# A change to a kernel

A Trainium2 kernel in raw Bass. Each change is traced through the code before it is run; then its result is given, and at the end why.

## The inputs

From the reference program:

~~~python
kernel_name = 'mk_perceiver_d2_seqx_r2_5acb4f'
~~~

The reference program's inputs, by name, type and shape:

~~~text
x: float32 [32, 32, 512]
ctx_1024: float32 [32, 257, 512]
L0_xattn_Wq: float32 [512, 512]
L0_xattn_bq: float32 [512]
L0_xattn_Wk: float32 [512, 512]
L0_xattn_bk: float32 [512]
L0_xattn_Wv: float32 [512, 512]
L0_xattn_bv: float32 [512]
L0_xattn_Wo: float32 [512, 512]
L0_xattn_bo: float32 [512]
L0_attn_Wq: float32 [512, 512]
L0_attn_Wk: float32 [512, 512]
L0_attn_Wv: float32 [512, 512]
L0_attn_gate_w: float32 [512, 512]
L0_attn_gate_b: float32 [512]
L0_attn_p_w: float32 [512, 512]
L0_attn_p_b: float32 [512]
L0_attn_out_w: float32 [512, 512]
L0_attn_out_b: float32 [512]
L0_attn_clock_w: float32 [512, 16]
L0_attn_clock_b: float32 [16]
L0_attn_ln1_g: float32 [512]
L0_attn_ln1_b: float32 [512]
L0_attn_ln2_g: float32 [512]
L0_attn_ln2_b: float32 [512]
L0_attn_mlp_w1: float32 [512, 2048]
L0_attn_mlp_b1: float32 [2048]
L0_attn_mlp_w2: float32 [2048, 512]
L0_attn_mlp_b2: float32 [512]
L0_ffn_Wg: float32 [512, 2048]
L0_ffn_bg: float32 [2048]
L0_ffn_Wu: float32 [512, 2048]
L0_ffn_bu: float32 [2048]
L0_ffn_Wd: float32 [2048, 512]
L0_ffn_bd: float32 [512]
L0_ffn_Wq: float32 [512, 512]
L0_ffn_keys: float32 [4, 64, 2, 64]
L0_ffn_down_embed: float32 [2048, 512]
L0_ffn_up_embed: float32 [2048, 512]
L1_xattn_ln_g: float32 [512]
L1_xattn_ln_b: float32 [512]
L1_xattn_Wq: float32 [512, 1024]
L1_xattn_Wkv: float32 [512, 2048]
L1_xattn_Wm: float32 [512, 1024]
L1_xattn_Wo: float32 [1024, 512]
L1_xattn_bo: float32 [512]
L1_attn_A: float32 [128]
L1_attn_Wb: float32 [512, 128]
L1_attn_bb: float32 [128]
L1_attn_Wc: float32 [128, 512]
L1_attn_bc: float32 [512]
L1_attn_Wd: float32 [512, 512]
L1_attn_bd: float32 [512]
L1_attn_Wdelta: float32 [512, 128]
L1_attn_bdelta: float32 [128]
L1_ffn_fast_b: float32 [16, 16]
L1_ffn_w_fc: float32 [2048, 512]
L1_ffn_w_proj: float32 [512, 2048]
L1_ffn_u: float32 [2048, 16]
L1_ffn_v: float32 [16, 512]
L1_ffn_gate: float32 []
~~~

## The kernel

This version passes the check below. Parts that the changes do not touch are left out, as marked.

~~~python
import numpy as np
import concourse.bass as bass
from concourse import mybir
from contextlib import ExitStack
B, L, D = 32, 32, 512
N = B * L
M = 257
KT_ = D // 128
TT = N // 128
C2 = N // 512
F = 2048
NQ = F // 512
TOPK = int(2 * np.log(L))
NKEYS, NEXP, PH = 64, 2048, 4
# ... lines 15 to 61 left out
TABLE_AT, at = {}, 0
# ... lines 63 to 71 left out
COLUMN_AT, at = {}, 0
# ... lines 73 to 76 left out
def perceiver(nc, dram, out):
# ... lines 78 to 83 left out
    with ctx:
# ... lines 85 to 90 left out
        def tab(name, rows=128):
            a, n = TABLE_AT[name]
            return consts[0:rows, a:a + n]
# ... lines 94 to 96 left out
        XT = sb("XT", [128, 4, N])
# ... lines 98 to 101 left out
        last_high, last_low = sb("last_high", [128, 4, 32], f32r), sb("last_low", [128, 4, 32], f32r)
        last_raw = tab("rot").rearrange("p (k b) -> p k b", k=4)
        PIECES = 8
        with ExitStack() as until_last:
            def shared(name, shape):
                return until_last.enter_context(nc.sbuf_tensor(name, shape, f32))
            Y = shared("Y", [128, 4, N])
            XN = shared("XN", [128, 4, N])
            H = shared("H", [128, 2, 4, N])
# ... lines 111 to 117 left out
        with ExitStack() as until_last:
            def part(name, shape):
                return until_last.enter_context(nc.sbuf_tensor(name, shape, f32r))
            y_low = part("y_low", [128, 4, N])
            y_high = part("y_high", [128, 4, N])
# ... lines 123 to 127 left out
        with ExitStack() as until_last:
# ... lines 129 to 132 left out
            wmh = shared_r("wmh", [128, 2, 4, 512])
# ... lines 134 to 136 left out
            wml = shared_r("wml", [128, 2, 4, 512])
# ... lines 138 to 175 left out
        banks = [ctx.enter_context(nc.psum_tensor(f"bank{i}", [128, 512], f32)) for i in range(8)]
        act_bank_full, act_bank_free = sem("act_bank_full"), sem("act_bank_free")
        dve_bank_full, dve_bank_free = sem("dve_bank_full"), sem("dve_bank_free")
# ... lines 179 to 194 left out
        S = {n: sem(n) for n in (
            "b_ckln", "b_clock", "b_gsp", "b_gcs", "b_gcp", "b_pdif", "b_pexp", "b_sq", "b_rn", "b_cos",
            "c_topin", "c_topexp", "c_p", "c_kb", "c_fac", "c_ee", "c_mul", "c_y", "c_wq",
            "w_high", "w_low", "x_high", "x_low", "h_high", "h_low",
            "d_self", "d_zero", "d_max", "d_ct", "d_chi", "d_clo", "d_whi", "d_wlo", "d_last",
            "d_lhi", "d_llo", "d_xhi", "d_xlo", "d_phi", "d_plo", "d_kv",
# ... lines 201 to 210 left out
        UA, UV = Units(banks[0:4]), Units(banks[4:8])
# ... lines 212 to 267 left out
        def W(name):
            return arena[:, slot_of[name], :, :]
        RA = region([("m", (TT, 128)), ("mt", (TT, 128)), ("qs", (2, 512)), ("C", (1, 8)), ("cx", (8, 4)),
# ... lines 271 to 280 left out
        RC = region([("sim", (8, 512)), ("kb", (4, 128)), ("Tx", (8, PH, 32)), ("Ex", (8, PH, 32)), ("Ry", (8, PH, 64)),
                     ("Ey", (8, PH, 64)), ("eq", (1, 2048)), ("s", (4, 512)), ("xv", (1, 8)),
                     ("pj", (2, 512)), ("tv", (8, 8)), ("ti", (8, 8)), ("cand", (PH, 64)), ("rep", (PH, 64)),
                     ("t8", (PH, 8)), ("na", (PH, 8)), ("z", (1, 4)), ("rz", (1, 4)), ("ge", (PH, 8)), ("rs", (PH, 8)),
                     ("sd", (8, 64)), ("sel", (PH, 64))])
        RT = RC
        CWQ = XN[:, 2:4].rearrange("p a b -> p (a b)").rearrange("p (k n) -> p k n", k=4)
        hid_raw = R[:, 16384:16384 + 1024].rearrange("p (i n) -> p i n", i=2)
        SJ = [H[:, 0], H[:, 1], XN]
        R2 = R[:, 10304:14400]
        RD = region([("tail", (8, 128)), ("vtail", (1, 1024)), ("pt", (4, 512))], base=R2, limit=4096)
        RD["vt"] = Y[:, :, :]
# ... lines 293 to 295 left out
        RDa = region([("p", (4, 612)), ("kv", (2, 8, 64))], base=arena[:, 2:4, :, :].rearrange("p s a b -> p (s a b)"), limit=4096)
        XNf = XN[:, :, :].rearrange("p a b -> p (a b)")
        RDx = region([("o", (8, CT)), ("q", (2, 8, 64)), ("ptail", (1, 512)), ("aot", (2, 256))], base=XNf, limit=4096)
        OUT1 = RDx["o"]
        stage_out = [R[:, 5152:5152 + 4096].rearrange("p (b o t) -> p b o t", b=PAIRS, o=4),
# ... lines 301 to 307 stand in the diff
            keys = kts[bb // 2 % 2].rearrange("p o i m -> p o (i m)")
            return keys[:, :, 289 * (bb % 2):289 * (bb % 2) + 289]
        def probs(bb, g, a, n):
            at_ = 320 * (bb % 2) + (a + 33 if bb % 2 else a)
            return RDa["p"][:, g, at_:at_ + n]
# ... lines 313 to 352 left out
        def ch(c):
            return slice(512 * c, 512 * c + 512)
        def cs(cc):
            return slice(CT * cc, CT * cc + CT)
        def tl(t):
            return slice(128 * t, 128 * t + 128)
        block = ctx.enter_context(nc.Block())
        @block.tensor
        def _(pe):
# ... lines 362 to 367 left out
            def open_act(key):
                u = UA.new(key)
                if u >= 4:
                    pe.wait_ge(act_bank_free, u - 3)
                return UA.banks[u % 4]
            def open_dve(key):
                u = UV.new(key)
                if u >= 4:
                    pe.wait_ge(dve_bank_free, u - 3)
                return UV.banks[u % 4]
            def on_act(key):
                pe.wait_ge(act_bank_free, UA.at[key] + 1)
            def on_dve(key):
                pe.wait_ge(dve_bank_free, UV.at[key] + 1)
            def weight(name):
                pe.wait_ge(slot_full[slot_of[name]], 16 * load_no[name])
            def free_after_act(name):
                released[name] = (act_bank_full, UA.n)
            def free_after_dve(name):
                released[name] = (dve_bank_full, UV.n)
            def linear(bank, w, cols_, x, xc, more=False):
                for k in range(4):
                    last = mm(bank, w[:, k, cols_], x[:, k, xc], start=(k == 0), stop=(k == 3 and not more))
                return last
# ... lines 392 to 420 left out
            for t in range(TT):
# ... lines 422 to 425 left out
                mm(b[:, :], tab("dc", 1), RA["bq"][0:1, 0, :], start=False, stop=True).then_inc(act_bank_full, 1)
# ... lines 427 to 430 left out
                mm(b[:, :], tab("dc", 1), RA["bk"][0:1, 0, :], start=False, stop=True).then_inc(dve_bank_full, 1)
# ... lines 432 to 445 left out
            for o in range(4):
                for c in range(C2):
                    b = open_act(("av", o, c))
                    linear(b[:, :], W("av"), tl(o), LQ, ch(c)).then_inc(act_bank_full, 1)
# ... lines 450 to 452 left out
            for o in range(4):
                for c in range(C2):
                    b = open_dve(("ao", o, c))
                    linear(b[:, :], W("ao"), tl(o), LK, ch(c)).then_inc(dve_bank_full, 1)
            free_after_dve("ao")
            end_stage()
            def project_half(w, o, c):
                b = open_act((w, o, c))
                linear(b[:, :], W(w), tl(o), XN, ch(c)).then_inc(act_bank_full, 1)
# ... lines 462 to 485 left out
            def rotations(o):
                for i, w in enumerate(("bq", "bk")):
                    for c in range(C2):
                        on_act((w, o, c))
                        b = open_dve(("r" + w, o, c))
                        mm(b[:, :], tab("rot"), H[:, 0, i, ch(c)], start=True, stop=True).then_inc(dve_bank_full, 1)
# ... lines 492 to 584 left out
            for o in range(4):
                for c in range(C2):
                    b = open_dve(("bo", o, c))
                    linear(b[:, :], W("bo"), tl(o), RB["ot"], ch(c)).then_inc(dve_bank_full, 1)
# ... lines 589 to 624 left out
            for c in range(C2):
                features(2, c)
                normed(pe, 2, c)
                for o in range(4):
                    b = open_act(("cq", o, c))
                    linear(b[:, :], CWQ, tl(o), Y, ch(c)).then_inc(act_bank_full, 1)
            on_act(("cq", 3, C2 - 1))
            pe.wait_ge(S["c_kb"], 16)
            for t in range(TT):
                b = open_act(("sim", t))
                for j in range(4):
                    last = mm(b[:, tl(j)], H[:, 0, j, tl(t)], RC["kb"][:, j, :], start=True, stop=True)
                last.then_inc(act_bank_full, 1)
            pe.wait_ge(S["x_low"], 2 * C2)
            for j in range(NQ):
                for o in range(4):
                    for c in range(C2):
                        b = open_act(("cg", j, o, c))
                        split_linear(b, ("cg", j), o, y_high, y_low, c).then_inc(act_bank_full, 1)
                        b = open_dve(("cu", j, o, c))
                        split_linear(b, ("cu", j), o, y_high, y_low, c).then_inc(dve_bank_full, 1)
                    piece_used[piece_no[(("cg", j), o)]] = (act_bank_full, UA.n)
# ... lines 647 to 680 stand in the diff
                for o in units:
                    b = open_dve(("mem", pr, o)) if o in (2, 3) else open_act(("mem", pr, o))
                    for k in range(4):
                        wh, wl = wmh[:, o // 4, k, tl(o % 4)], wml[:, o // 4, k, tl(o % 4)]
                        for n_, (w_, c_) in enumerate(((wh, cth), (wh, ctl), (wl, cth))):
                            last = mm(b[:, :].rearrange("p (a c) -> p a c", a=2), w_, c_[:, k, :, :],
                                      start=(k == 0 and n_ == 0), stop=(k == 3 and n_ == 2))
                    last.then_inc(dve_bank_full if o in (2, 3) else act_bank_full, 1)
            def last_memory():
                on_act(("mrow", 1))
                b = open_act("m256")
                for o in range(OT1):
                    last = nc.tensor.transpose(b[:, 32 * o:32 * o + 32], last_rows[0:32, tl(o)], tab("ident", 32)[:, 0:32])
                last.then_inc(act_bank_full, 1)
            def projections():
                for g_, (w, half) in enumerate(GROUPS):
                    for c in range(C2):
                        if g_ == 0:
                            pe.wait_ge(S["d_xlo"], c + 1)
                        for o in range(4):
                            n = 4 * g_ + o
                            pe.wait_ge(S["d_plo"], n + 1)
                            b = open_act((w, half, o, c))
# ... lines 704 to 743 left out
                        last = nc.tensor.transpose(b[:, tl(g)], probs(bb, g, 128 * blk, 128), tab("ident"))
# ... lines 745 to 767 left out
            pe.wait_ge(S["d_wlo"], 2)
# ... lines 769 to 775 left out
            pe.wait_ge(S["d_llo"], 1)
# ... lines 777 to 845 left out
            for c in range(C2):
# ... lines 847 to 849 left out
                linear(b[:, :], e_delta_b, slice(0, 128), Y, ch(c)).then_inc(act_bank_full, 1)
# ... lines 851 to 926 left out
            def step(ins):
                ins.then_inc(step_sem, 1)
                steps[0] += 1
                eng.wait_ge(step_sem, steps[0])
# ... lines 931 to 934 left out
        def _(act):
            end_stage, step = common(act, act_step)
            fn = nc.scalar.activation
            def unit(key):
                u = UA.at[key]
                act.wait_ge(act_bank_full, u + 1)
                return UA.banks[u % 4]
            def copy_out(dst, src):
                fn(dst, src, ACT.Copy).then_inc(act_bank_free, 1)
            def vrow(key):
                act.wait_ge(dve_bank_free, UV.at[key] + 1)
# ... lines 946 to 958 left out
            def features(l, c, dst=None, key="feat"):
                spec = LNS[l]
                for k in range(4):
                    b = unit((key, l, c, k))
                    x = (spec["dst"] if dst is None else dst)[:, k, ch(c)]
                    if spec["g"] and dst is None:
                        fn(x, b[:, :], ACT.Identity, scale=col(spec["g"], k), bias=col(spec["b"], k)).then_inc(act_bank_free, 1)
                    else:
                        copy_out(x, b[:, :])
            def split_high(n):
                if n < len(pieces):
# ... lines 970 to 973 left out
                    fn(piece_high[:, n % PIECES], W(name)[:, :, tl(o)], ACT.Copy).then_inc(S["w_high"], 1)
            act.wait_ge(in_consts, 32)
            act.wait_ge(a_var, 1)
            fn(small[:, 0:8], RA["mv"][:, :, 1], ACT.Sqrt, bias=tab("eps")).then_inc(a_std, 1)
# ... lines 978 to 1009 left out
            def log1pexp(z, t, done):
                step(fn(t, z, ACT.Abs))
                step(fn(t, t, ACT.Exp, scale=-1.0))
                fn(t, t, ACT.Ln, bias=tab("one")[0:z.shape[0], :]).then_inc(done, 1)
# ... lines 1014 to 1053 left out
            for o in range(4):
                if o < 3:
                    powers_in(o + 1)
                for h in range(4):
                    b = unit(("s", o, h))
                    fn(RB["p"][:, h, :], b[:, 0:256], ACT.Exp, scale=32 ** -0.5).then_inc(act_bank_free, 1)
# ... lines 1060 to 1069 left out
            def inputs(c):
                features(1, c)
                normed(act, 1, c)
                for k in range(4):
                    fn(xn_high[:, k, ch(c)], XN[:, k, ch(c)], ACT.Copy).then_inc(S["x_high"], 1)
# ... lines 1075 to 1082 left out
            for j in range(NQ):
                for i, (o, c) in enumerate(b1_order(j)):
                    n = 8 * j + i
                    b = unit(("b1", j, o, c))
                    if n >= 2:
                        act.wait_ge(S["h_low"], n - 1)
                    fn(hid_raw[:, n % 2], b[:, :], ACT.Gelu, bias=col("L0_attn_mlp_b1", 4 * j + o)).then_inc(act_bank_free, 1)
                    act.wait_ge(act_bank_free, UA.at[("b1", j, o, c)] + 1)
                    fn(hid_high[:, o, ch(c)], hid_raw[:, n % 2], ACT.Copy).then_inc(S["h_high"], 1)
# ... lines 1092 to 1103 left out
                features(2, c)
                if c == 0:
                    deviations(2, 1)
                for o in range(4):
                    copy_out(H[:, 0, o, ch(c)], unit(("cq", o, c))[:, :])
            for c in range(C2):
# ... lines 1110 to 1115 stand in the diff
                fn(RT["sd"], RT["sd"], ACT.Exp).then_inc(S["c_topexp"], 1)
            def hidden_high(u):
                j, o, c = u // 8, u // 2 % 4, u % 2
                vrow(("cu", j, o, c))
                fn(hid_high[:, o, ch(c)], RC["s"][:, u % 4, :], ACT.Copy).then_inc(S["h_high"], 1)
            for j in range(NQ):
                for o in range(4):
                    for c in range(C2):
                        u = 8 * j + 2 * o + c
                        b = unit(("cg", j, o, c))
                        if u >= 4:
                            act.wait_ge(S["h_low"], 32 + u - 3)
                        fn(RC["s"][:, u % 4, :], b[:, :], ACT.Silu, bias=col("L0_ffn_bg", 4 * j + o)
                           ).then_inc(act_bank_free, 1)
                        if 2 * o + c:
                            hidden_high(u - 1)
                        if 2 * o + c == 3:
                            exponentials_of(2 * j)
                    if o < 3:
                        split_high(piece_no[(("cg", j), o)] + PIECES)
                        split_high(piece_no[(("cu", j), o)] + PIECES)
# ... lines 1137 to 1165 stand in the diff
            hidden(0, 5)
            for n in range(4, TT * NQ):
                products(n)
                j, t = (n + 2) // TT, (n + 2) % TT
                if j < NQ:
                    if j >= 3 and t == 0:
                        act.wait_ge(dve_bank_full, UV.at[("cf", j - 3, TT - 1)] + 1)
                    hidden(j, t)
            act.wait_ge(S["d_last"], 16)
            fn(last_high[:, :, :], last_raw, ACT.Copy).then_inc(S["d_lhi"], 1)
            act.wait_ge(dve_bank_full, UV.at[("cf", 1, TT - 1)] + 1)
            for h in range(2):
                act.wait_ge(slot_full[slot_of[("dm", h)]], 16 * load_no[("dm", h)])
                fn(wmh[:, h], W(("dm", h)), ACT.Copy).then_inc(S["d_whi"], 1)
            end_stage()
            def split_high(pr):
# ... lines 1182 to 1184 left out
                fn(cth[:, :, :, :], ct if pr else ct_first, ACT.Copy).then_inc(S["d_chi"], 1)
# ... lines 1186 to 1190 left out
            def d_piece_high(n):
                if n < 4 * len(GROUPS):
# ... lines 1193 to 1196 left out
                    fn(dp_high[:, n % 4], W(name)[:, :, tl(n % 4)], ACT.Copy).then_inc(S["d_phi"], 1)
            def exponentials(bb):
                for g in range(4):
# ... lines 1200 to 1202 left out
                    if bb >= 2:
                        act.wait_ge(dve_bank_full, UV.at[("ptail", bb // 2 - 1)] + 1)
# ... lines 1205 to 1220 left out
            for c, more in ((0, (5, 6)), (1, (7,))):
                features(3, c)
                normed(act, 3, c)
                fn(dx_high[:, :, ch(c)], XN[:, :, ch(c)], ACT.Copy).then_inc(S["d_xhi"], 1)
# ... lines 1225 to 1264 left out
            fn(small[:, 34:35], small[:, 33:34], ACT.Ln, bias=tab("one")).then_inc(S["e_a"], 1)
# ... lines 1266 to 1284 left out
            fn(v_parts[:, 0], vT, ACT.Copy).then_inc(S["f_vhi"], 1)
# ... lines 1286 to 1288 left out
            def inputs(c):
                for k in range(4):
                    fn(Yh[:, k, ch(c)], unit(("feat", 5, c, k))[:, :], ACT.Copy).then_inc(S["f_yhi"], 1)
            def low_rank_mix(c):
                fn(Z2[:, ch(c)], unit(("z2", c))[0:LR, :], ACT.Copy, scale=col("gate", 0, LR)).then_inc(S["f_zhi"], 1)
# ... lines 1294 to 1304 left out
            def f_up(j, c):
                if j:
                    act.wait_ge(dve_bank_full, UV.at[("fp", j - 1, c, 3)] + 1)
# ... lines 1308 to 1329 left out
        def _(dve):
            end_stage, step = common(dve, dve_step)
            v = nc.vector
            def unit(key):
                u = UV.at[key]
                dve.wait_ge(dve_bank_full, u + 1)
                return UV.banks[u % 4]
            def on_act(key):
                dve.wait_ge(act_bank_free, UA.at[key] + 1)
# ... lines 1339 to 1364 left out
            def add_to_stream(key, o, c, bias=None):
                b = unit(key)
                x = XT[:, o, ch(c)]
                if bias is None:
                    v.tensor_tensor(x, b[:, :], x, ALU.add).then_inc(dve_bank_free, 1)
                else:
                    v.scalar_tensor_tensor(x, b[:, :], bias, x, ALU.add, ALU.add).then_inc(dve_bank_free, 1)
# ... lines 1372 to 1419 left out
            eq = RA["eq"][0:32, :, :]
# ... lines 1421 to 1442 left out
            for c in range(C2):
                v.scalar_tensor_tensor(RB["ck"][0:16, 0, ch(c)], RB["ck"][0:16, 0, ch(c)], 0.0, RB["t"][0:16, 0, ch(c)],
                                       ALU.max, ALU.add).then_inc(S["b_clock"], 1)
# ... lines 1446 to 1449 left out
            def gates(o):
# ... lines 1451 to 1464 left out
                for c in range(C2):
                    b = unit(("ck", o, c))
                    v.tensor_tensor(p[:, ch(c)], b[:, :], p[:, ch(c)], ALU.mult).then_inc(dve_bank_free, 1)
# ... lines 1468 to 1473 left out
            def rotate(o):
                for w, t_ in (("bq", t0), ("bk", t1)):
                    for c in range(C2):
                        b = unit(("r" + w, o, c))
                        v.tensor_tensor(t_[:, ch(c)].rearrange("p (b l) -> p b l", **byb),
                                        b[:, :].rearrange("p (b l) -> p b l", **byb),
                                        tab("sin").unsqueeze(1).to_broadcast([128, 16, L]), ALU.mult).then_inc(dve_bank_free, 1)
# ... lines 1481 to 1490 left out
            def spread_norm(o):
                for c in range(C2):
                    for i, x in enumerate((q, k)):
                        b = unit(("n", o, i, c))
                        v.tensor_tensor(x[:, ch(c)], b[:, :], x[:, ch(c)], ALU.mult).then_inc(dve_bank_free, 1)
            def normalise(o):
                for u in range(4):
# ... lines 1498 to 1500 left out
                    v.tensor_tensor(RB["out"][:, 2 * u:2 * u + 2, :].rearrange("p t (h n) -> p (t h) n", n=32), b[:, :, 0:32],
                                    den.unsqueeze(2).to_broadcast([128, 8, 32]), ALU.mult).then_inc(dve_bank_free, 1)
# ... lines 1503 to 1514 left out
            for o in range(4):
                for c in range(C2):
                    b = unit(("bo", o, c))
                    v.scalar_tensor_tensor(Y[:, o, ch(c)], b[:, :], col("L0_attn_out_b", o), Y[:, o, ch(c)], ALU.add, ALU.add
                                           ).then_inc(dve_bank_free, 1)
# ... lines 1520 to 1535 left out
            for j in range(NQ):
                for i, (o, c) in enumerate(b1_order(j)):
                    n = 8 * j + i
                    dve.wait_ge(S["h_high"], n + 1)
                    v.tensor_tensor(hid_low[:, o, ch(c)], hid_raw[:, n % 2], hid_high[:, o, ch(c)].bitcast(f32), ALU.subtract
                                    ).then_inc(S["h_low"], 1)
# ... lines 1542 to 1557 left out
            def route_keys(t):
                on_act(("sim", t))
                for n in range(8):
                    sim = RC["sim"][:, t, 64 * n:64 * n + 64]
                    last = v.max(RT["tv"][:, n, :], sim)
                step(last)
                for n in range(8):
                    sim = RC["sim"][:, t, 64 * n:64 * n + 64]
# ... lines 1566 to 1578 left out
            def route_chosen(t):
# ... lines 1580 to 1582 left out
                v.tensor_tensor(RT["sd"], RC["sim"][:, t, :].rearrange("p (n k) -> p n k", n=8),
                                RT["tv"][:, :, 0:1].to_broadcast([128, 8, 64]), ALU.subtract).then_inc(S["c_topin"], 1)
# ... lines 1585 to 1589 left out
            def route_counts(t):
# ... lines 1591 to 1596 left out
                step(v.scalar_tensor_tensor(RC["Tx"][:, t].rearrange("p h x -> p (h x)"), count_eq[:, :, 0], -8.0, count_eq[:, :, 1],
                                            ALU.add, ALU.add))
            def route_ranks(t):
                e4 = rank_eq.rearrange("p (h y) a -> p h y a", h=PH)
                step(v.tensor_tensor(e4, iota8.unsqueeze(1).to_broadcast([128, PH, 64, 8]),
                                     keys8[:, 4:8, :].unsqueeze(2).to_broadcast([128, PH, 64, 8]), ALU.is_equal))
                step(v.tensor_tensor(rank_eq, rank_eq, rank8.to_broadcast([128, 256, 8]), ALU.mult))
            def route_factors(t):
                added(rank_eq)
                v.tensor_tensor(RC["Ry"][:, t].rearrange("p h y -> p (h y)"), rank_eq[:, :, 0], rank_eq[:, :, 1], ALU.add)
                dve.wait_ge(S["c_topexp"], t + 1)
                step(v.tensor_tensor(RT["rep"], RT["rep"], RT["sel"], ALU.mult))
                step(v.tensor_reduce(RT["rs"].rearrange("p h a -> p (h a)"), RT["rep"].rearrange("p h (a b) -> p (h a) b", a=8),
                                     AX.X, ALU.add))
                step(v.tensor_reduce(RT["z"][:, 0, :], RT["rs"], AX.X, ALU.add))
                step(v.reciprocal(RT["rz"][:, 0, :], RT["z"][:, 0, :]))
                rz = RT["rz"][:, 0, :].unsqueeze(2)
                step(v.tensor_tensor(RT["rs"], RT["rs"], RT["ge"], ALU.mult))
                step(v.tensor_tensor(RT["rs"], RT["rs"], rz.to_broadcast([128, PH, 8]), ALU.mult))
                v.tensor_reduce(RC["xv"][:, 0, t:t + 1], RT["rs"].rearrange("p h a -> p (h a)"), AX.X, ALU.add)
                v.tensor_copy(RC["Ey"][:, t], RT["sd"][:, 4:8, :])
                v.tensor_tensor(RC["Ex"][:, t], RT["sd"][:, 0:4, 0:32], rz.to_broadcast([128, PH, 32]), ALU.mult
# ... lines 1619 to 1624 stand in the diff
                v.tensor_tensor(hid_low[:, o, ch(c)], RC["s"][:, u % 4, :], hid_high[:, o, ch(c)].bitcast(f32), ALU.subtract
                                ).then_inc(S["h_low"], 1)
            for j in range(NQ):
                for o in range(4):
                    for c in range(C2):
                        u = 8 * j + 2 * o + c
                        on_act(("cg", j, o, c))
                        b = unit(("cu", j, o, c))
                        v.scalar_tensor_tensor(RC["s"][:, u % 4, :], b[:, :], col("L0_ffn_bu", 4 * j + o), RC["s"][:, u % 4, :],
                                               ALU.add, ALU.mult).then_inc(dve_bank_free, 1)
                        if 2 * o + c:
                            hidden_low(u - 1)
                        if 2 * o + c < 6:
                            ROUTE[2 * o + c](2 * j)
                        elif c == 0:
                            route_keys(2 * j + 1)
                    if o < 3:
                        split_low(piece_no[(("cg", j), o)] + PIECES)
                        split_low(piece_no[(("cu", j), o)] + PIECES)
                hidden_low(8 * j + 7)
                split_low(piece_no[(("cg", j), 3)] + PIECES)
                split_low(piece_no[(("cu", j), 3)] + PIECES)
# ... lines 1647 to 1698 stand in the diff
                v.tensor_tensor(ctl[:, :, :, :], ct if pr else ct_first, cth[:, :, :, :].bitcast(f32), ALU.subtract
                                ).then_inc(S["d_clo"], 1)
            def d_piece_low(n):
                if n < 4 * len(GROUPS):
                    dve.wait_ge(S["d_phi"], n + 1)
                    v.tensor_tensor(dp_low[:, n % 4], W(GROUPS[n // 4])[:, :, tl(n % 4)], dp_high[:, n % 4].bitcast(f32),
                                    ALU.subtract).then_inc(S["d_plo"], 1)
            def values(bb):
                for blk in range(2):
                    for half in range(2):
                        b = unit(("vt", bb, blk, half))
                        v.tensor_copy(RD["vt"][:, 2 * (bb % 2) + blk, 512 * half:512 * half + 512], b[:, :]).then_inc(dve_bank_free, 1)
# ... lines 1711 to 1719 left out
            def memory(pr):
                for o in (2, 3):
# ... lines 1722 to 1724 left out
                    v.tensor_copy(kts[pr % 2][:, o, :, 0:256], b[:, :].rearrange("p (i m) -> p i m", i=2)).then_inc(dve_bank_free, 1)
            def weighted(bb):
                b, i = unit(("pv", bb)), bb % 2
                v.tensor_tensor(RDx["aot"][:, i, :].rearrange("p (g d) -> p g d", g=4),
                                b[:, 0:256].rearrange("p (g d) -> p g d", g=4),
                                small[:, 24 + 4 * i:28 + 4 * i].unsqueeze(2).to_broadcast([128, 4, 64]), ALU.mult
                                ).then_inc(dve_bank_free, 1)
            def output(cc):
                for o in range(4):
                    x = XT[:, o, cs(cc)]
                    v.scalar_tensor_tensor(x, unit(("dw", cc, o))[:, 0:CT], col("L1_xattn_bo", o), x, ALU.add, ALU.add
                                           ).then_inc(dve_bank_free, 1)
# ... lines 1737 to 1750 left out
            for pr in range(PAIRS):
# ... lines 1752 to 1758 left out
                for half in range(2):
                    v.tensor_copy(RD["vtail"][:, 0, 512 * half:512 * half + 512], unit(("vtail", pr, half))[:, :]
                                  ).then_inc(dve_bank_free, 1)
                if pr and pr % (CB // 2) == 0:
                    output(pr // (CB // 2) - 1)
                for bb in (b0, b1):
                    for blk in range(2):
                        v.tensor_copy(RD["pt"][:, 2 * (bb % 2) + blk, :], unit(("prT", bb, blk))[:, :]).then_inc(dve_bank_free, 1)
                v.tensor_copy(RDx["ptail"][:, 0, :], unit(("ptail", pr))[:, :]).then_inc(dve_bank_free, 1)
# ... lines 1768 to 1783 left out
            def rounded(n, row, after=None):
# ... lines 1785 to 1789 left out
                v.tensor_scalar(w, w, 1.5 * 2.0 ** 23, -1.5 * 2.0 ** 23, ALU.add, ALU.add).then_inc(S["f_round"], 1)
            def rounded_up(n, j):
                row = unit(("rs", j))
                def factors():
                    at_ = slice(512 * j, 512 * j + 512)
                    dve.wait_ge(in_small, 112)
                    v.tensor_tensor(u_row[0:LR], u_raw[0:LR, at_], row[0:LR, :], ALU.mult).then_inc(dve_bank_free, 1)
# ... lines 1797 to 1801 left out
            v.tensor_copy(proj_row, unit(("rs", "p"))[:, :]).then_inc(dve_bank_free, 1)
# ... lines 1803 to 1816 left out
            for c in range(C2):
                b = unit(("bb", c))
                v.scalar_tensor_tensor(bbar[:, ch(c)], b[:, :], col("L1_attn_bb"), dl[:, ch(c)], ALU.add, ALU.mult
                                       ).then_inc(dve_bank_free, 1)
# ... lines 1821 to 1827 left out
            dve.wait_ge(dve_bank_free, UV.at[("bb", C2 - 1)] + 1)
# ... lines 1829 to 1831 left out
            for o in range(4):
                for c in range(C2):
                    add_to_stream(("ed", o, c), o, c, small[:, 36 + o:37 + o])
                if o == 1:
                    dve.wait_ge(S["f_vhi"], 1)
                    v.tensor_tensor(v_parts[:, 1], vT, v_parts[:, 0].bitcast(f32), ALU.subtract).then_inc(S["f_vlo"], 1)
# ... lines 1838 to 1840 left out
            def inputs_low(c):
                if c:
                    on_act(("z", 0))
                for k in range(4):
                    dve.wait_ge(S["f_yhi"], 4 * c + k + 1)
                    b = UA.banks[UA.at[("feat", 5, c, k)] % 4]
                    v.tensor_tensor(Yl[:, k, ch(c)], b[:, :], Yh[:, k, ch(c)].bitcast(f32), ALU.subtract).then_inc(act_bank_free, 1)
# ... lines 1848 to 1853 left out
            def low_rank():
                for c in range(C2):
                    dve.wait_ge(S["f_zhi"], c + 1)
                    v.scalar_tensor_tensor(Z2[32:48, ch(c)], UA.banks[UA.at[("z2", c)] % 4][32:48, :],
                                           cols[32:48, COLUMN_AT["gate"]:COLUMN_AT["gate"] + 1], Z2[32:48, ch(c)].bitcast(f32),
                                           ALU.mult, ALU.subtract).then_inc(act_bank_free, 1)
# ... lines 1860 to 1865 left out
            def f_add(j, c):
                for o in range(4):
                    x = XT[:, o, ch(c)]
                    v.scalar_tensor_tensor(x, unit(("fp", j, c, o))[:, :], SCALE["s"][:, 0, 16 + o:17 + o], x, ALU.mult, ALU.add
                                           ).then_inc(dve_bank_free, 1)
            low_rank()
            for j in range(NQ):
# ... lines 1873 to 1878 left out
                elif j == 1:
# ... lines 1880 to 1884 left out
        def _(pool):
# ... lines 1886 to 1890 left out
            for o in range(4):
                for i, w in enumerate(("bq", "bk")):
                    pool.wait_ge(act_bank_free, UA.at[(w, o, C2 - 1)] + 1)
                    pool.wait_ge(dve_bank_full, UV.at[("r" + w, o, C2 - 1)] + 1)
                    x3 = H[:, 0, i, :].rearrange("p (b l) -> p b l", l=L)
                    g.tensor_tensor(x3, x3, tab("cos").unsqueeze(1).to_broadcast([128, B, L]), ALU.mult).then_inc(S["b_cos"], 1)
# ... lines 1897 to 1905 stand in the diff
            g.memset(RDa["p"], 0.0).then_inc(S["d_zero"], 1)
            pool.wait_ge(S["d_zero"], 2)
            pool.wait_ge(act_bank_free, UA.at["m256"] + 1)
            for pr in range(PAIRS):
                pool.wait_ge(S["d_kv"], 32 * (pr + 1))
                if pr == 1:
                    pool.wait_ge(spilled[0], 16 * len(GROUPS) // 2)
                elif pr >= 2:
                    pool.wait_ge(act_bank_full, UA.at[("sc", 2 * (pr - 2) + 1, 3)] + 1)
                if pr:
                    pool.wait_ge(dve_bank_full, UV.at[("vtail", pr - 1, 1)] + 1)
                last_key = RDm["m256"][:, :, 2 * pr:2 * pr + 2].unsqueeze(3)
# ... lines 1918 to 1925 left out
            for n in range(8 * NQ):
# ... lines 1927 to 1930 left out
        def _(sp):
# ... lines 1932 to 1952 left out
            sp.dma_start(XT[:, :, :], dram["xT"].rearrange("(k p) n -> p k n", p=128)).then_inc(in_xT, 16)
# ... lines 1954 to 1977 left out
            sp.dma_start(RC["kb"], dram["key_blocks"]).then_inc(S["c_kb"], 16)
            sp.dma_start(last_raw, dram["ctx_lastT"].rearrange("(k p) b -> p k b", p=128)).then_inc(S["d_last"], 16)
# ... lines 1980 to 2038 left out
            sp.wait_ge(dve_bank_full, UV.at[("mem", PAIRS - 1, 3)] + 1)
# ... lines 2040 to 2053 left out
            for c in range(C2):
                for o in range(4):
                    sp.wait_ge(dve_bank_free, UV.at[("fp", NQ - 1, c, o)] + 1)
                    sp.dma_start(rows_out[:, o, ch(c)], XT[:, o, ch(c)]).then_inc(out_stored, 16)
# ... lines 2058 to 2116 left out
~~~

## The check

Each version is built for the chip and then run in the instruction-level simulator with its race detector on. The run must end, and the outputs must be finite and agree with the reference within bounds. A version can fail by a data race, a semaphore race, a deadlock, NaN or inf, wrong values, a read of memory that it has not written, or a refusal by the build. The simulator fills memory that was never written with NaN and refuses most reads of bytes that still belong to an earlier tile.

## Change 1, to the kernel above

~~~diff
--- before.py
+++ after.py
@@ -301,7 +301,8 @@
                      XNf.rearrange("p (b o t) -> p b o t", b=PAIRS, o=4)]
         norms = H[:, 0, 2, 0:512]
         gate_buf, p_buf = [H[:, 1, 0, :], H[:, 1, 3, :]], [H[:, 1, 1, :], RB["p2"][:, 0, :]]
-        EE = RC["sim"].rearrange("p t n -> p (t n)").rearrange("p (i n) -> p i n", i=2)
+        EE = [RC["sim"][:, 0:4].rearrange("p t n -> p (t n)"), RC["sim"][:, 4:8].rearrange("p t n -> p (t n)"),
+              RC["s"].rearrange("p t n -> p (t n)")]
         ct = H[:, 0, 0:2, :].rearrange("p k (b m) -> p (k b m)", b=2).rearrange("p (k b m) -> p k b m", k=4, b=2)
         ct_first = arena[:, 3, :, :].rearrange("p k (b m) -> p k b m", b=2)
         def batch_keys(bb):
@@ -647,34 +648,54 @@
                     piece_used[piece_no[(("cu", j), o)]] = (dve_bank_full, UV.n)
                 down("cd", j, S["h_low"], 32)
             released["pieces"] = (dve_bank_full, UV.n)
-            pe.wait_ge(S["c_y"], C2)
+            pe.wait_ge(S["c_y"], 4 * C2)
             STEPS, LEAD, LAG = TT * NQ, 3, 5
-            for n in range(-LEAD, STEPS + LAG):
-                j, t = (n + LEAD) // TT, (n + LEAD) % TT
-                if j < NQ:
-                    if t == 0:
-                        weight(("ce", j))
-                    b = open_act(("ce", j, t))
-                    linear(b[:, :], W(("ce", j)), tl(t % 4), Y, ch(t // 4)).then_inc(act_bank_full, 1)
-                    if t == TT - 1:
-                        free_after_act(("ce", j))
+            def factors_in(n):
                 j, t = n // TT, n % TT
-                if 0 <= n < STEPS:
-                    pe.wait_ge(S["c_p"], n + 1)
-                    b = open_dve(("pt", j, t))
-                    for e in range(4):
-                        last = nc.tensor.transpose(b[:, tl(e)], RC["pj"][:, t % 2, tl(e)], tab("ident"))
+                if t == 0:
+                    weight(("ce", j))
+                b = open_act(("ce", j, t))
+                linear(b[:, :], W(("ce", j)), tl(t % 4), Y, ch(t // 4)).then_inc(act_bank_full, 1)
+                if t == TT - 1:
+                    free_after_act(("ce", j))
+            def factor_rows(n):
+                j, t = n // TT, n % TT
+                pe.wait_ge(S["c_p"], n + 1)
+                b = open_dve(("pt", j, t))
+                for e in range(4):
+                    last = nc.tensor.transpose(b[:, tl(e)], RC["pj"][:, t % 2, tl(e)], tab("ident"))
+                last.then_inc(dve_bank_full, 1)
+            def factors_out(n):
+                j, t = n // TT, n % TT
+                if t == 0:
+                    weight(("cf", j))
+                if n >= STEPS - 4:
+                    on_dve(("pt", j, t))
+                elif t % 4 == 0:
+                    on_dve(("pt", j, t + 3))
+                b = open_dve(("cf", j, t))
+                if n >= STEPS - 4:
+                    for o in range(4):
+                        last = linear(b[:, tl(o)], W(("cf", j)), tl(o), SJ[j % 3], tl(t))
                     last.then_inc(dve_bank_full, 1)
-                j, t = (n - LAG) // TT, (n - LAG) % TT
-                if n >= LAG:
-                    if t == 0:
-                        weight(("cf", j))
-                    if t % 4 == 0:
-                        on_dve(("pt", j, t + 3))
-                    b = open_dve(("cf", j, t))
+                else:
                     linear(b[:, :], W(("cf", j)), tl(t % 4), SJ[j % 3], ch(t // 4)).then_inc(dve_bank_full, 1)
-                    if t == TT - 1:
-                        free_after_dve(("cf", j))
+                if t == TT - 1:
+                    free_after_dve(("cf", j))
+            for n in range(LEAD):
+                factors_in(n)
+            for n in range(STEPS):
+                if n + LEAD < STEPS:
+                    factors_in(n + LEAD)
+                else:
+                    factors_out(2 * n - STEPS - 2)
+                factor_rows(n)
+                if n + LEAD >= STEPS:
+                    factors_out(2 * n - STEPS - 1)
+                elif n >= LAG:
+                    factors_out(n - LAG)
+            factors_out(STEPS - 2)
+            factors_out(STEPS - 1)
             end_stage()
             def memory(pr, units):
                 pe.wait_ge(S["d_clo"], pr + 1)
@@ -1110,6 +1131,18 @@
                 fn(y_high[:, :, ch(c)], Y[:, :, ch(c)], ACT.Copy).then_inc(S["x_high"], 1)
             for t in range(TT):
                 copy_out(RC["sim"][:, t, :], unit(("sim", t))[:, :])
+            def products(n):
+                j, t = n // TT, n % TT
+                if n < TT:
+                    act.wait_ge(S["c_fac"], n + 1)
+                if n >= 3:
+                    act.wait_ge(S["c_mul"], n - 2)
+                for h in range(PH):
+                    for x in range(8):
+                        a = 512 * h + 64 * x
+                        last = fn(EE[n % 3][:, a:a + 64], RC["Ey"][:, t, h, :], ACT.Copy,
+                                  scale=RC["Ex"][:, t, h, 8 * j + x:8 * j + x + 1])
+                last.then_inc(S["c_ee"], 1)
             def exponentials_of(t):
                 act.wait_ge(S["c_topin"], t + 1)
                 fn(RT["rep"], RT["rep"], ACT.Exp)
@@ -1137,29 +1170,19 @@
                 hidden_high(8 * j + 7)
                 split_high(piece_no[(("cg", j), 3)] + PIECES)
                 split_high(piece_no[(("cu", j), 3)] + PIECES)
+                if j == NQ - 1:
+                    products(0)
                 exponentials_of(2 * j + 1)
                 for o in range(4):
                     split_high(piece_no[(("cd", j), o)] + PIECES)
-            def products(n):
-                j, t = n // TT, n % TT
-                if n >= 2:
-                    act.wait_ge(S["c_mul"], n - 1)
-                for h in range(PH):
-                    for x in range(8):
-                        a = 512 * h + 64 * x
-                        last = fn(EE[:, n % 2, a:a + 64], RC["Ey"][:, t, h, :], ACT.Copy,
-                                  scale=RC["Ex"][:, t, h, 8 * j + x:8 * j + x + 1])
-                last.then_inc(S["c_ee"], 1)
             def hidden(j, t):
                 b = unit(("ce", j, t))
                 fn(SJ[j % 3][:, t % 4, ch(t // 4)], b[:, :], ACT.Silu).then_inc(act_bank_free, 1)
-            act.wait_ge(S["c_fac"], TT)
-            for n in range(2):
-                products(n)
+            products(1)
+            act.wait_ge(S["h_low"], 32 + 8 * NQ)
+            products(2)
             act.wait_ge(dve_bank_full, UV.at[("cd", 3, C2 - 1, 3)] + 1)
-            hidden(0, 0)
-            products(2)
-            for t in range(1, 4):
+            for t in range(4):
                 hidden(0, t)
             products(3)
             hidden(0, 4)
@@ -1619,6 +1642,33 @@
                                 ).then_inc(S["c_fac"], 1)
             ROUTE = [route_keys, route_pairs, route_chosen, route_counts, route_ranks, route_factors]
             DOWN_PIECES = {(0, 1): 1, (0, 2): 2, (0, 3): 3, (1, 1): 4, (1, 2): 5}
+            LAST_PIECES = {(0, 0): 1, (0, 1): 2, (0, 2): 3, (0, 3): 4, (1, 0): 5}
+            flat = RC["eq"][:, 0, :]
+            tmp = flat.rearrange("p (h x y) -> p h x y", h=PH, x=8)
+            def spread(j, t):
+                n = TT * j + t
+                xs = slice(8 * j, 8 * j + 8)
+                if n:
+                    dve.wait_ge(S["c_p"], n)
+                step(v.tensor_tensor(tmp, RC["Tx"][:, t, :, xs].unsqueeze(3).to_broadcast([128, PH, 8, 64]),
+                                     RC["Ry"][:, t].unsqueeze(2).to_broadcast([128, PH, 8, 64]), ALU.is_gt))
+                dve.wait_ge(S["c_ee"], n + 1)
+                v.tensor_tensor(flat, flat, EE[n % 3], ALU.mult).then_inc(S["c_mul"], 1)
+                dve.wait_ge(S["c_mul"], n + 1)
+                step(v.tensor_tensor(flat[:, 0:1024], flat[:, 0:1024], flat[:, 1024:2048], ALU.add))
+                pj = RC["pj"][:, t % 2, :]
+                if n >= 2:
+                    dve.wait_ge(dve_bank_full, UV.at[("pt", (n - 2) // TT, (n - 2) % TT)] + 1)
+                last = v.tensor_tensor(pj, flat[:, 0:512], flat[:, 512:1024], ALU.add)
+                if j == NQ - 1:
+                    step(last)
+                    last = v.tensor_tensor(pj[:, 511:512], pj[:, 511:512], RC["xv"][:, 0, t:t + 1], ALU.add)
+                last.then_inc(S["c_p"], 1)
+            def weigh(j, t):
+                on_act(("ce", j, 3 if t < 4 else 7))
+                b = unit(("pt", j, t))
+                x = SJ[j % 3][:, :, tl(t)]
+                v.tensor_tensor(x, b[:, :].rearrange("p (e n) -> p e n", e=4), x, ALU.mult).then_inc(dve_bank_free, 1)
             def hidden_low(u):
                 j, o, c = u // 8, u // 2 % 4, u % 2
                 dve.wait_ge(S["h_high"], 32 + u + 1)
@@ -1647,52 +1697,41 @@
                 for c in range(C2):
                     for o in range(4):
                         add_to_stream(("cd", j, c, o), o, c, col("L0_ffn_bd", o) if j == 0 else None)
-                        if (c, o) in DOWN_PIECES:
-                            ROUTE[DOWN_PIECES[c, o]](2 * j + 1)
+                        after = DOWN_PIECES if j < NQ - 1 else LAST_PIECES
+                        if (c, o) in after:
+                            ROUTE[after[c, o]](2 * j + 1)
+                        if (j, c, o) == (NQ - 1, 1, 1):
+                            spread(0, 0)
                         if c == C2 - 1:
                             split_low(piece_no[(("cd", j), o)] + PIECES)
-            flat = RC["eq"][:, 0, :]
-            tmp = flat.rearrange("p (h x y) -> p h x y", h=PH, x=8)
-            def spread(j, t):
-                n = TT * j + t
-                xs = slice(8 * j, 8 * j + 8)
-                if n:
-                    dve.wait_ge(S["c_p"], n)
-                step(v.tensor_tensor(tmp, RC["Tx"][:, t, :, xs].unsqueeze(3).to_broadcast([128, PH, 8, 64]),
-                                     RC["Ry"][:, t].unsqueeze(2).to_broadcast([128, PH, 8, 64]), ALU.is_gt))
-                dve.wait_ge(S["c_ee"], n + 1)
-                v.tensor_tensor(flat, flat, EE[:, n % 2, :], ALU.mult).then_inc(S["c_mul"], 1)
-                dve.wait_ge(S["c_mul"], n + 1)
-                step(v.tensor_tensor(flat[:, 0:1024], flat[:, 0:1024], flat[:, 1024:2048], ALU.add))
-                pj = RC["pj"][:, t % 2, :]
-                if n >= 2:
-                    dve.wait_ge(dve_bank_full, UV.at[("pt", (n - 2) // TT, (n - 2) % TT)] + 1)
-                last = v.tensor_tensor(pj, flat[:, 0:512], flat[:, 512:1024], ALU.add)
-                if j == NQ - 1:
-                    step(last)
-                    last = v.tensor_tensor(pj[:, 511:512], pj[:, 511:512], RC["xv"][:, 0, t:t + 1], ALU.add)
-                last.then_inc(S["c_p"], 1)
-            def weigh(j, t):
-                on_act(("ce", j, 3 if t < 4 else 7))
-                b = unit(("pt", j, t))
-                x = SJ[j % 3][:, :, tl(t)]
-                v.tensor_tensor(x, b[:, :].rearrange("p (e n) -> p e n", e=4), x, ALU.mult).then_inc(dve_bank_free, 1)
-            LAG = 5
-            for n in range(TT * NQ + LAG + 1):
-                if n < TT * NQ:
+            STEPS, LEAD, LAG = TT * NQ, 3, 5
+            def from_factors(n):
+                j, t = n // TT, n % TT
+                if n >= STEPS - 4:
+                    b = unit(("cf", j, t))
+                    v.tensor_tensor(XT[:, :, tl(t)], b[:, :].rearrange("p (o n) -> p o n", o=4), XT[:, :, tl(t)], ALU.add
+                                    ).then_inc(dve_bank_free, 1)
+                else:
+                    add_to_stream(("cf", j, t), t % 4, t // 4)
+            def memory_low(h):
+                dve.wait_ge(S["d_whi"], h + 1)
+                v.tensor_tensor(wml[:, h], W(("dm", h)), wmh[:, h].bitcast(f32), ALU.subtract).then_inc(S["d_wlo"], 1)
+            for n in range(1, STEPS + 1):
+                if n < STEPS:
                     spread(n // TT, n % TT)
-                if 1 <= n <= TT * NQ:
-                    weigh((n - 1) // TT, (n - 1) % TT)
-                if n > LAG:
-                    j, t = (n - 1 - LAG) // TT, (n - 1 - LAG) % TT
-                    add_to_stream(("cf", j, t), t % 4, t // 4)
-                if n == TT * NQ:
-                    dve.wait_ge(S["d_lhi"], 1)
-                    v.tensor_tensor(last_low[:, :, :], last_raw, last_high[:, :, :].bitcast(f32), ALU.subtract).then_inc(S["d_llo"], 1)
-                if TT * NQ < n <= TT * NQ + 2:
-                    h = n - TT * NQ - 1
-                    dve.wait_ge(S["d_whi"], h + 1)
-                    v.tensor_tensor(wml[:, h], W(("dm", h)), wmh[:, h].bitcast(f32), ALU.subtract).then_inc(S["d_wlo"], 1)
+                if n + LEAD > STEPS:
+                    from_factors(2 * n - STEPS - 4)
+                weigh((n - 1) // TT, (n - 1) % TT)
+                if n + LEAD > STEPS:
+                    from_factors(2 * n - STEPS - 3)
+                elif n > LAG:
+                    from_factors(n - 1 - LAG)
+            dve.wait_ge(S["d_lhi"], 1)
+            v.tensor_tensor(last_low[:, :, :], last_raw, last_high[:, :, :].bitcast(f32), ALU.subtract).then_inc(S["d_llo"], 1)
+            memory_low(0)
+            from_factors(STEPS - 2)
+            memory_low(1)
+            from_factors(STEPS - 1)
             end_stage()
             def split_low(pr):
                 dve.wait_ge(S["d_chi"], pr + 1)
@@ -1897,9 +1936,11 @@
             end_stage()
             end_stage()
             pool.wait_ge(dve_bank_full, UV.at[("cu", NQ - 1, 3, C2 - 1)] + 1)
+            pool.wait_ge(S["h_low"], 32 + 8 * NQ)
             for c in range(C2):
-                g.tensor_tensor(Y[:, :, ch(c)], y_high[:, :, ch(c)].bitcast(f32), y_low[:, :, ch(c)].bitcast(f32), ALU.add
-                                ).then_inc(S["c_y"], 1)
+                for k in range(4):
+                    g.tensor_tensor(Y[:, k, ch(c)], y_high[:, k, ch(c)].bitcast(f32), y_low[:, k, ch(c)].bitcast(f32), ALU.add
+                                    ).then_inc(S["c_y"], 1)
             end_stage()
             pool.wait_ge(act_bank_full, UA.at[("dq", 1, 3, C2 - 1)] + 1)
             g.memset(RD["tail"], 0.0).then_inc(S["d_zero"], 1)
~~~

### Trace

1. The hunks in order.
 - EE becomes a list of three [128, 2048] buffers: `sim[:,0:4]`, `sim[:,4:8]` and `RC["s"]`.
 - PE waits `c_y` for 8. The tail changes to `factors_in`, `factor_rows`, `factors_out`, and the last four `cf` banks hold four outputs by one token tile.
 - ACT defines `products` earlier, with per-step `c_fac` and `c_mul` waits. Products 0 to 2 move ahead of `hidden`.
 - DVE moves `spread` and `weigh` up, runs spread(0,0) inside the last `cd` loop, uses LAST_PIECES, and takes a new tail with `from_factors` and `memory_low`.
 - Pool waits `h_low` and splits the Y sum into eight operations.

2. EE shapes. `sim` is (8, 512), so each half is 4*512 = 2048 columns, and `s` is (4, 512) = 2048. `a` reaches 512*3+64*7 = 1984, plus 64 = 2048. All fit.

3. Can products(0) overwrite `sim` rows 0 to 3 before routing has read them? It runs at j = 3, after that j's `exponentials_of(6)`, which waited `c_topin` 7. The printed reads of `sim` are in `route_keys` and the `sd` subtract carrying the `c_topin` increment. Seven increments mean rows 0 to 6 are read. Ex and Ey of t=0 are covered by `act.wait_ge(S["c_fac"], n + 1)`. Parts of `route_chosen` are left out, so only the printed reads are judged.

4. products(1) writes rows 4 to 7, and row 7 is the late one. It follows `exponentials_of(7)`, whose `act.wait_ge(S["c_topin"], t + 1)` needs 8, so row 7 has been subtracted. `c_fac` 2 is also required.

5. products(2) writes `RC["s"]`, which hidden_high and hidden_low read. `h_low` gets 32 increments from b1 (NQ*8) and 32 from this FFN. The wait is 32+32 = 64, so hidden_low(31) has finished, and it waited for `h_high` 64, which covers ACT's own reads. Both readers are behind it.

6. Reuse of EE. products(3) waits `c_mul` 1, so multiply 0 has read EE[0]. products(31) waits 29, multiply 28, and 31%3 = 28%3 = 1. Rotation by three matches `n - 2`.

7. spread(0,0) on DVE runs after the add (3,1,1). LAST_PIECES puts route 5 at (1,0), so route_factors(7) is already issued. Could its read of `rank_eq`, possibly in `eq`, still be running when `tmp` is written? Several `step` waits follow the Ry sum in route_factors, the last after the `rs` multiply by rz, and the DVE queue is strict FIFO. Those waits separate them. spread(0,0) then waits `c_ee` 1; ACT issues products(0) before `exponentials_of(7)` and needs only `c_fac` 1, so there is no cycle. route_keys(7) ran at o=3, c=0, ahead of LAST_PIECES.

8. The start. ACT does products 1 and 2, waits for cd(3,1,3), then hidden(0,0..3), products(3), hidden(0,4), hidden(0,5). PE opens ce 0, 1, 2, then ce 3 at n=0, then rows(0) on `c_p` 1. DVE spread(1) needs `c_ee` 2, weigh(0) needs ce(0,3) freed, spread(3) needs `c_ee` 4. ACT products(3) needs `c_mul` 1, already given. weigh(4) needs hidden(0,7), issued after products(5), which needs `c_mul` 3; spread(2) gives that earlier. This advances.

9. The order of UV banks. PE: n=5 gives pt5, cf0; n=28 gives pt28, cf23; n=29 gives cf24, pt29, cf25; n=30 gives cf26, pt30, cf27; n=31 gives cf28, pt31, cf29; then cf30, cf31. DVE: n=6 weighs 5, takes cf0; n=29 weighs 28, takes cf23; n=30 takes cf24, weighs 29, takes cf25; n=31 takes cf26, 30, cf27; n=32 takes cf28, 31, cf29; then 30, 31. The two orders agree, so `dve_bank_free` counts name the right units.

10. Tail cycles. cf24 needs pt27, weighed at DVE n=28. DVE's spread(30) precedes its cf24 and waits pt28, which PE did earlier; spread(31) waits pt29, which PE issues before cf25. cf28 needs pt28 (DVE n=29), cf29 needs pt29 (n=30), cf30 needs pt30 (n=31), cf31 needs pt31 (n=32). DVE at n=32 needs cf28, then pt31, both issued by PE before cf30. No loop.

11. The new `cf` layout. Steps 28 to 31 are t = 4..7, tokens 512 to 1023. Each covers all four o, where the old form covered one o over all 512; the coverage is equal. `linear(b[:, tl(o)], ...)` runs four groups one after another in one bank. The Trainium skill says a group's start clears the whole bank's written bits but not its data. Each group ends before the next starts, on disjoint columns, so nothing is lost. The SJ columns `tl(t)` are ready by `on_dve(("pt", j, t))`. The add reads one PSUM input, 4*128 columns, legal on VectorE.

12. Does cf28 read XT stale? cf20 to cf23 wrote that half; spread(30) and spread(31) contain `step` waits in between.

13. Removed waits. `c_fac` TT is replaced by n+1 for n<8; later j reuse the same t, so all are covered. hidden(0,0) still follows the cd wait.

14. `wml`: previously memory_low(0) came after the add of cf27. It now comes after cf29, and memory_low(1) after cf30, so the older readers are at least as far along, and `d_whi` is still awaited. The slot loads that feed `d_whi` are in lines left out, but PE needs nothing from memory_low to issue cf30 and cf31. `last_low` keeps its `d_lhi` wait.

15. Pool. `h_low` 64 depends on ACT and DVE work that needs no `c_y`. Eight increments match 4*C2 = 8, so ce starts after all of Y. The cu wait that protects y_high and y_low stays.

16. Is `flat` or `tmp` now defined earlier than a left-out helper expects? That cannot be seen; the printed route code does not use them.

17. Weighing: no printed line leaves an open fault. The riskiest new access is the early write of EE[1] and EE[2] over `sim` and `s`. It is closed by `c_topin` 8 through `exponentials_of(7)` and by `act.wait_ge(S["h_low"], 32 + 8 * NQ)`. A pass is forecast, with the left-out routing lines as the remaining risk.

Verdict before the run: it passes the check (chance of passing: 83 in 100).

### Result

The version passed the check. It also gave the right result on a Trainium2 chip.

## Why change 1 passed

A near version failed with a data race:

~~~text
PsumBankConflict: PSUM bank conflict (core 0): PE WRITE(bank6) and the earlier DVE READ(bank6) both use PSUM bank 6, partitions 0-31, and nothing orders them: the earlier instruction is DVE instruction #1165 and engine PE is only synchronized with DVE instructions through #1164.
Prior Instruction I-18051 : DVE TensorTensor wait:S[dve_bank_full]>=263 out=[dt.float32@XT_set:[[4096, 128], [1, 512]]] in=[dt.float32@bank6_set:[[512, 128], [1, 512]], dt.float32@XT_set:[[4096, 128], [1, 512]]] op=AluOpType.add  update:S[dve_bank_free]++1
[cut]
~~~

From that version to this one:

~~~diff
--- before.py
+++ after.py
@@ -1720,8 +1720,8 @@
                 if n < STEPS:
                     spread(n // TT, n % TT)
-                if n + LEAD > STEPS + 1:
+                if n + LEAD > STEPS:
                     from_factors(2 * n - STEPS - 4)
                 weigh((n - 1) // TT, (n - 1) % TT)
-                if n + LEAD > STEPS + 1:
+                if n + LEAD > STEPS:
                     from_factors(2 * n - STEPS - 3)
                 elif n > LAG:
~~~

The easiest place to break is the bank count of the tail. `open_dve` waits `dve_bank_free` at `u - 3`, a plain count, so DVE must free units in the order in which PE opens them. That rule comes from the code.

PE's order at the end is cf23, cf24, pt29, cf25, cf26, pt30, cf27. DVE matches it through `if n + LEAD > STEPS:`, true from n = 30: from_factors(24), weigh 29, from_factors(25). At n = 31 it takes 26, pt30, 27.

The near version tests `STEPS + 1`, true only from n = 31. At n = 30 it falls to `elif n > LAG:`, so weigh 29 comes first, then cf24, and cf25 is never taken. Weigh 29's increment then counts as cf24's.

The message fits: a contiguous 512-column add into XT waiting for 263 is unit 262, bank 4 + 262 % 4 = 6. If that is cf24, pt30 is unit 266 on the same bank and waits for 263 frees. Weigh 29 supplies the 263rd, just before the add: synchronized through #1164, while the read is #1165. The pair is likely cf24 and pt30, since the message names neither. The cf25 addend would also have been lost (not run).

The trace in hindsight. The forecast was right, and step 9 decided it: it lists PE's and DVE's unit orders around n = 28 to 32, and they recount as stated. The near version breaks exactly that match. Step 3 rested partly on left-out `route_chosen` lines, step 14 on unseen slot loads, and step 16 left `flat` and `tmp` open. The simulator pass settles these for the check, including the early writes of EE over `sim` and `s`. The separate chip run gave the right result. Step 17 named the early writes of EE[1] and EE[2] as the riskiest access; the near version shows the paired tail order was at least as delicate.

To carry over. When a change reorders the tail of two engines that share banks through a counted semaphore, list the units in opening order and in freeing order for the first changed trip: one changed condition lets a later unit's free stand in for an earlier one.
